# A change to a kernel

A Trainium2 kernel in raw Bass. Each change is traced through the code before it is run; then its result is given, and at the end why.

## The inputs

From the reference program:

~~~python
kernel_name = 'mk_prb_d1_jaxref_r4_0d889c'
_drawn_inputs = setup_inputs
def setup_inputs(seed: int=0):
    np.random.seed(seed)
    _w = jnp.asarray
    def _L0_attn_setup():
        import jax, jax.numpy as jnp
        import numpy as np
        B, S, E, H = (2, 512, 512, 16)
        NOPE, ROPE, VD = (128, 64, 128)
        QH = NOPE + ROPE
        LORA = 128
        ROPE_THETA = 10000.0
        EPS = 1e-06
        def _rope(xp, cos, sin):
            d2 = xp.shape[-1] // 2
            x1, x2 = (xp[..., :d2], xp[..., d2:])
            return jnp.concatenate([x1 * cos - x2 * sin, x2 * cos + x1 * sin], axis=-1)
        key = jax.random.key(seed)
        ks = jax.random.split(key, 5)
        sd = lambda n: 1.0 / np.sqrt(n)
        return {'x': jax.random.normal(ks[0], (B, S, E), jnp.float32), 'wq': jax.random.normal(ks[1], (E, H * QH), jnp.float32) * sd(E), 'wkv_a': jax.random.normal(ks[2], (E, LORA + ROPE), jnp.float32) * sd(E), 'wkv_b': jax.random.normal(ks[3], (LORA, H * (NOPE + VD)), jnp.float32) * sd(LORA), 'wo': jax.random.normal(ks[4], (H * VD, E), jnp.float32) * sd(H * VD), 'kv_norm_scale': jnp.ones((LORA,), jnp.float32)}
    _L0_attn_in = _L0_attn_setup()
    def _L0_ffn_setup():
        import math
        import jax, jax.numpy as jnp
        import numpy as np
        DIM = 512
        RANK = 8
        B, T = (4, 1024)
        def _orthogonal(key, n):
            a = jax.random.normal(key, (n, n), dtype=jnp.float32)
            q, r = jnp.linalg.qr(a)
            q = q * jnp.sign(jnp.diagonal(r))[None, :]
            return q
        key = jax.random.key(seed)
        kx, kf = jax.random.split(key)
        x = jax.random.normal(kx, (B, T, DIM), dtype=jnp.float32)
        fkeys = jax.random.split(kf, RANK)
        factors = jnp.stack([_orthogonal(fkeys[r], DIM) * (r + 1) ** (-0.5) for r in range(RANK)])
        bias = jnp.zeros((DIM,), dtype=jnp.float32)
        return {'x': x, 'factors': factors, 'bias': bias}
    _L0_ffn_in = _L0_ffn_setup()
    _d = {'L0_attn_x': _L0_attn_in['x'], 'L0_attn_wq': _L0_attn_in['wq'], 'L0_attn_wkv_a': _L0_attn_in['wkv_a'], 'L0_attn_wkv_b': _L0_attn_in['wkv_b'], 'L0_attn_wo': _L0_attn_in['wo'], 'L0_attn_kv_norm_scale': _L0_attn_in['kv_norm_scale'], 'L0_ffn_factors': _L0_ffn_in['factors'], 'L0_ffn_bias': _L0_ffn_in['bias']}
    _x0 = _d['L0_attn_x']
    _d['L0_attn_x'] = jax.random.normal(jax.random.fold_in(jax.random.key(seed), 1), (1, 2048, 512), dtype=_x0.dtype)
    del _x0
    return _d
def setup_inputs(seed=0):
    import zlib
    import numpy as np
    out = dict(_drawn_inputs(seed))
    spreads = {'L0_attn_kv_norm_scale': (1.0, 0.2), 'L0_ffn_bias': (0.0, 0.1)}
    factors = {}
    for name, (base, spread) in spreads.items():
        noise = np.random.default_rng([zlib.crc32(name.encode()), seed]).standard_normal(out[name].shape)
        drawn = base * np.exp(spread * noise) if base else spread * noise
        out[name] = jnp.asarray(drawn.astype(out[name].dtype))
    for name, factor in factors.items():
        out[name] = (out[name] * factor).astype(out[name].dtype)
    return out
~~~

## The kernel

This version passes the check below. Parts that the changes do not touch are left out, as marked.

~~~python
from contextlib import ExitStack
import numpy as np
import concourse.bass as bass
from concourse import mybir
F32, F32R = mybir.dt.float32, mybir.dt.float32r
F16, BF16 = mybir.dt.float16, mybir.dt.bfloat16
ALU = mybir.AluOpType
ACT = mybir.ActivationFunctionType
AX_X = mybir.AxisListType.X
P = 128
S, E, H = 2048, 512, 16
NOPE, ROPE, VD, LORA, RANK = 128, 64, 128, 128, 8
QH, HALF = NOPE + ROPE, ROPE // 2
CH = 512
NT, NC, KE, QT = S // P, S // CH, E // P, CH // P
# ... lines 16 to 26 left out
NU = NC * H
PAIRS = tuple(QT * c // 2 + n for c in (ORDER[0],) + tuple(range(NC - 1)) for n in range(QT // 2))
FFN = tuple(QT * c + t for c in ORDER for t in range(QT))
FFN_UNITS = (H - 4,) + tuple(k * H + 4 for k in range(1, NC))
ADDS = NF - KE
SQUARED = 1 + ADDS // QT
SBANKS, OB, MB = 4, 4, 5
MBANKS = 3
NEX, NST = 4, 8
def chunk(i):
    return ORDER[i // H]
def tile(n):
    return 2 * PAIRS[n // 2] + n % 2
def both(p):
    return slice(2 * PAIRS[p], 2 * PAIRS[p] + 2)
def pieces(c, r):
    w = [CH] * c + [(r + 1) * P]
    if c and r == 0:
        w[c - 1:] = [CH - P, 2 * P]
    return [(sum(w[:p]), n) for p, n in enumerate(w)]
GTILES = tuple(range(3, 14, 2))
FIRST = [sum(QT * (chunk(m) + 1) for m in range(i)) for i in range(NU + 1)]
PIECES = FIRST[NU]
def piece(i, r, p):
    return FIRST[i] + r * (chunk(i) + 1) + p
def shrink(c):
    return 2.0 ** -(24 + (0, 1, 2, 2)[c])
def score_bank(n):
    return n % (SBANKS + 1) if n < FIRST[1] else (n + 1) % SBANKS
def bank_before(n):
    return max(m for m in range(max(0, n - SBANKS - 1), n) if score_bank(m) == score_bank(n))
def rows_done(R):
    i, r = divmod(R, QT)
    return piece(i, r, chunk(i)) + 1
def pe_at(e):
    return (e - 1, 0) if e % H == 0 else (e - 2, 3)
def value_tiles(i, r):
    if not 1 <= i <= NU or i == NU - 2:
        return range(0)
    n = QT * (chunk(i - 1) + 1)
    c = chunk(i) if i < NU else 0
    cuts = (0, n, n, n, n) if i == NU else (0, 0, 0, 0, n) if c == 0 else (0, 0, 0, n // 2, n) if c == 1 else (0, 0, n // 3, 2 * n // 3, n)
    return range(cuts[r], cuts[r + 1])
def fills(i, r):
    out = []
    if i == 0:
        out += [[("tq", 1), ("tkv", 1), ("sq1", 2)], [("wabs", 1), ("nrm", 2), ("wpe", 2)],
                [("tq", 2), ("tkv", 2), ("q", 1), ("wpe_low", 2)], [("wabs", 2)]][r]
    if r == 0:
        if 1 <= i < NU - 1:
            out.append(("q", i + 1))
        if 1 <= i <= H:
            out.append(("nv", i - 1))
        if i == SQUARED + 1:
            out.append(("nf", 0))
# ... lines 82 to 95 stand in the diff
            out.append(("tq", i + 2))
        if i // H == NC - 1 and i + 1 < NU and (i + 1) % H:
            out.append(("parts", i + 1))
    if i in FFN_UNITS:
        out.append(("ffn", FFN_UNITS.index(i) * QT + r))
    if r == 1:
        if i and i % 2 == 0 and i + 2 < H:
            out += [("wpe", i + 2), ("tq", i + 2)]
        if i and i + 2 <= H + 2:
            out.append(("tkv", i + 2))
        if 1 <= i <= H:
            out += [("wo", i - 1), ("wo_low", i - 1)]
        if H <= i < NU - 1:
            out.append(("den", i - 1))
        if i // H < NC - 1 and i + 1 < NU and (i + 1) % H:
            out.append(("parts", i + 1))
        if i % 2 and i + 3 < H:
            out += [("sk", i + 3), ("sqp", i + 3)]
    if r == 2 and i and i % 2 == 0 and i + 2 < H:
        out.append(("wpe_low", i + 2))
# ... lines 116 to 122 stand in the diff
            out.append(("wvo", i - 1))
        if i and i + 2 < H:
            out.append(("wabs", i + 2))
        if i + 1 < NU and (i + 1) % H == 0:
            out.append(("parts", i + 1))
        if i % 2 and i + 3 < H:
            out += [("sq0", i + 3), ("sqk", i + 3)]
        if 4 <= i + 3 <= H + 2:
            out.append(("sv", i + 3))
    if r == 3:
        if 1 <= i < H:
            out.append(("den", i - 1))
        if i < H:
            out += [("sqv", i), ("sqo", i)]
        if i % 2 and i + 3 < H:
            out.append(("sq1", i + 3))
    if 1 <= i < SQUARED:
        out.append(("fac", KE + (i - 1) * QT + r))
    for n, kind in enumerate(("sqf", None, "ffh", "ffl")):
        if i == SQUARED + n and kind:
            out.append((kind, r))
    for k in range(NC):
        if i == (k * H + 1 if k else 0):
            out.append(("bias", k * QT + r))
    return out
IN_BANKS = ("q", "pe", "tkv", "wvo", "tq", "wabs", "out", "ffn")
SOON = {"nv": 0, "nf": 1, "out": 2, "tq": 3, "q": 4, "nrm": 5}
def bank_order():
    pre = []
    for t in range(NT + 8):
        if t < NT:
            pre.append(("xt", t))
        if t == 1:
            pre.append(("na", 0))
        if t % 2 == 0 and 0 <= t - 8 < NT:
            pre.append(("kT", t // 2 - 4))
        if t == 7:
            pre.append(("nrm", 0))
        if t == 11:
            pre += [("tq", 0), ("tkv", 0)]
        if t == 12:
            pre.append(("pe", 0))
        if t == 14:
            pre.append(("wabs", 0))
        if t == NT + 1:
            pre.append(("q", 0))
    body = [k for i in range(NU + 2) for r in range(QT) for k in fills(i, r) if k[0] in IN_BANKS or k == ("nrm", 2)]
    return pre, body
def build(nc, x, wq, wkv_a, wkv_b, wo, kvs, factors, bias, rope_t, rope_n, out):
    ctx = ExitStack()
    with ctx:
        def sb(name, shape, dt):
            return ctx.enter_context(nc.sbuf_tensor(name, shape, dt))
        kTh = sb("kTh", [P, S], F16)
        kTl = sb("kTl", [P, S], F16)
# ... lines 178 to 220 left out
        rden = sb("rden", [P, 2, QT], F32)
# ... lines 222 to 230 left out
        ps = ctx.enter_context(nc.psum_tensor("ps", [P, 8, CH], F32))
# ... lines 232 to 246 left out
        acc_st = st[:, :, :, :, :].rearrange("p s t a n -> p (s t a n)").bitcast(F32).rearrange(
            "p (c t n) -> p c t n", c=2, t=QT)
        wa_f = vH[:, :, :].rearrange("p t n -> p (t n)").bitcast(F32)[:, 0:KE * QH].rearrange(
            "p (k n) -> p k n", k=KE)
        xn = ex
        wA_d = nc.dram_tensor("w_abs", [H, P, 2, E], F16).ap()
        wV_d = nc.dram_tensor("w_vo", [H, P, 2, E], F16).ap()
        wP_d = nc.dram_tensor("w_pe", [H // 2, P, 2, E], F16).ap()
        xT_d = nc.dram_tensor("x_t", [NC - 1, P, 2 * KE, CH], F16).ap()
        names = [
            "p_tq", "p_tkv", "p_wabs", "p_wvo", "p_xt", "p_kva", "p_kT", "p_ffn", "p_pe", "p_q", "p_out",
            "p_s", "p_pv", "p_na", "p_nf", "p_nrm", "p_nv",
            "a_sqv", "a_sqo", "a_r4", "a_r8", "a_sqa", "a_sqp", "a_sq0", "a_sq1", "a_sqk", "a_sqf", "a_wa", "a_sd", "a_xn", "a_xt", "a_sq", "a_rms", "a_kk", "a_kT", "a_ff", "a_wpe", "a_wo",
            "a_q", "a_parts", "a_o", "a_exp", "a_pH",
            "v_wa", "v_bn", "v_var", "v_rstd", "v_nmr", "v_xt", "v_rr", "v_kva",
            "v_kT", "v_ff", "v_scl", "v_na", "v_lat", "v_nf", "v_fstep", "v_fsc", "v_nrm",
            "v_nv", "v_vroot", "v_vw", "v_vinv", "v_vsc", "v_w2", "v_rd",
            "v_fourth", "v_prod", "v_root", "v_inv", "v_tau", "v_scale", "v_tq_hi", "v_tq", "v_tkv_hi", "v_tkv", "v_wabs_hi", "v_wabs", "v_wvo_hi",
            "v_wvo", "v_wpe", "v_wo", "v_q", "v_pe",
            "v_rm", "v_nm", "v_ffn", "v_ts", "v_den", "v_o", "v_out", "v_max",
            "g_zero", "g_const", "g_xn", "g_sk", "g_sv", "g_fac", "g_bias", "g_rot", "g_parts", "g_pL", "g_kk", "g_vH", "g_vL",
            "d_wq0", "d_wq1", "d_wo", "d_wp", "d_wk0", "d_wk1", "d_wk2", "d_wk3", "d_wv0", "d_wv1", "d_scl", "d_tab", "d_x0", "d_xb", "d_x1", "d_x2", "d_x3", "d_x4", "d_x5", "d_x6", "d_x7", "d_w", "d_wa", "d_bias",
            "d_ropen", "d_f0", "d_f1", "d_xTs", "d_bias2", "d_acc", "d_xT", "d_out",
            "d_sA0", "d_sA1", "d_sV0", "d_sV1", "d_sP", "d_lA0", "d_lA1", "d_lV0", "d_lV1", "d_lP"]
        names += [f"d_pT{n}" for n in range(NST)]
        z = {n: ctx.enter_context(nc.semaphore("s_" + n)) for n in names}
        pre_uses, body_uses = bank_order()
        NPRE = len(pre_uses)
        uses = pre_uses + body_uses
        use = {k: n for n, k in enumerate(uses)}
        bank_of = [[MB, MB + 1, MB + 2, OB][n % 4] if n < NPRE else MB + (n - NPRE) % MBANKS
                   for n in range(len(uses))]
        def f(ap):
            return ap.bitcast(F32)
        def bank(key):
            return ps[:, bank_of[use[key]], :]
        def norm_sums(kind, n):
            if (kind, n) in use:
                return bank((kind, n))[:, 0:4]
            return ps[:, OB, {"nrm": slice(0, 4), "nv": slice(4, 6), "nf": slice(8, 12)}[kind]]
        def by4(ap):
            return ap.rearrange("p (k n) -> p k n", k=KE)
        def latent_bank(p2):
            return ps[:, p2 % SBANKS, 0:2 * QH].rearrange("p (t n) -> p t n", t=2)
        def x_part(c, hl):
            return (xT if c == ORDER[0] else early[c])[:, hl, :, :]
        def x_tile(t, hl):
            return x_part(t // QT, hl)[:, :, (t % QT) * P:(t % QT + 1) * P]
        def x_in(t):
            c = t // QT
            if c in ORDER[:2]:
                return acc[:, ORDER.index(c), t % QT, :]
            return acc_st[:, c, t % QT, :]
        def residual(t):
            return acc[:, ORDER.index(t // QT) % 2, t % QT, :]
# ... lines 302 to 308 stand in the diff
            return z[f"d_pT{n % NST}"], 16 * (n // NST + 1)
        def pair(i):
            return i % H // 2
        def kv_cols(m):
            return slice(0 if m < H else P, 2 * P if m >= 3 else P)
        block = ctx.enter_context(nc.Block())
        @block.tensor
        def _(e):
            def three(o, a, b, first=True, last=True):
                e.matmul(o, a[0], b[0], start=first, stop=False)
                e.matmul(o, a[0], b[1], start=False, stop=False)
                return e.matmul(o, a[1], b[0], start=False, stop=last)
            def count(key):
                return key[1] // 2 + 1 if key[0] in ("pe", "nrm") else key[1] + 1
            def free_bank(key):
                n = use[key]
                before = [m for m in range(max(0, n - 8), n) if bank_of[m] == bank_of[n]]
                if before:
                    e.wait_ge(z["v_" + uses[before[-1]][0]], count(uses[before[-1]]))
                return bank(key)
            def outputs_bank_left():
                last = [k for k, b in zip(pre_uses, bank_of) if b == OB][-1]
                e.wait_ge(z["v_" + last[0]], count(last))
            def wq_transpose(h):
                b = free_bank(("tq", h))
                e.wait_ge(z[f"d_wq{h % 2}"], 16 * (h // 2 + 1))
                for k4 in range(KE):
                    ins = e.transpose(b[:, k4 * P:(k4 + 1) * P], wsq[:, h % 2, k4, :], ident[:, :])
                ins.then_inc(z["p_tq"], 1)
            def kv_transpose(m):
                b = free_bank(("tkv", m))
                if m < H:
                    e.wait_ge(z["g_sk"], m // 2 + 1)
                    ins = e.transpose(b[:, 0:P], wsk[:, m % 4, :], ident[:, :])
                if m >= 3:
                    e.wait_ge(z["g_sv"], m - 2)
                    ins = e.transpose(b[:, P:2 * P], wsv[:, m % 2, :], ident[:, :])
                ins.then_inc(z["p_tkv"], 1)
            def norm(key, ready, columns):
                if key in use:
                    free_bank(key)
                elif key == ("nv", 0):
                    e.wait_ge(z["a_exp"], 1 + max(n for n in range(FIRST[1]) if score_bank(n) == OB))
                elif key[0] == "nv":
                    e.wait_ge(z["v_o"], key[1])
                for name in ready:
                    e.wait_ge(z[name], count(key))
                e.matmul(norm_sums(*key)[:, 0:columns.shape[-1]], ones[:, :], columns, start=True, stop=True).then_inc(
                    z["p_" + key[0]], 1)
            def w_abs(h):
                b = free_bank(("wabs", h))
                e.wait_ge(z["v_tq"], h + 1)
                e.wait_ge(z["v_tkv"], h + 1)
                for k4 in range(KE):
                    cols = slice(k4 * P, (k4 + 1) * P)
# ... lines 364 to 400 left out
            def ffn(n):
                b = free_bank(("ffn", n))
                t = FFN[n]
                if n == 0:
                    e.wait_ge(z["v_ff"], KE)
                for k4 in range(KE):
                    x4 = [xT[:, a, k4, (t % QT) * P:(t % QT + 1) * P] for a in range(2)]
                    ins = three(b, x4, [ff[:, a, k4, :] for a in range(2)], k4 == 0, k4 == KE - 1)
                ins.then_inc(z["p_ffn"], 1)
            def q_latent(i):
                b = free_bank(("q", i))
                if i < H:
                    e.wait_ge(z["v_wabs"], i + 1)
                else:
                    e.wait_ge(z[f"d_lA{i % 2}"], 16 * ((i - H) // 2 + 1))
                    if i % H == 0:
                        e.wait_ge(z["d_xT"], 32 * (i // H))
                for k4 in range(KE):
                    ins = three(b, [wA[:, i % 2, a, k4 * P:(k4 + 1) * P] for a in range(2)],
                                [xT[:, a, k4, :] for a in range(2)], k4 == 0, k4 == KE - 1)
                ins.then_inc(z["p_q"], 1)
            def q_rope(i):
                b = free_bank(("pe", i))
                if i < H:
                    e.wait_ge(z["v_wpe"], i // 2 + 1)
                else:
                    e.wait_ge(z["d_lP"], 16 * ((i - H) // 2 + 1))
                for k4 in range(KE):
                    ins = three(b, [wP[:, a, k4 * P:(k4 + 1) * P] for a in range(2)],
                                [xT[:, a, k4, :] for a in range(2)], k4 == 0, k4 == KE - 1)
                ins.then_inc(z["p_pe"], 1)
            def scores(i, r, p):
                n = piece(i, r, p)
                k0, keys = pieces(chunk(i), r)[p]
                b = s_bank(n)[:, 0:keys]
                qs, ks = slice(r * P, (r + 1) * P), slice(k0, k0 + keys)
                if n > SBANKS:
                    e.wait_ge(z["a_exp"], bank_before(n) + 1)
                if n == SBANKS:
                    outputs_bank_left()
                if n < SBANKS:
                    e.wait_ge(z["v_kva"], NP - SBANKS + 1 + n)
                    e.wait_ge(z["a_kk"], NP - SBANKS + 1 + n)
                if i == 0 and r == 0 and p < NC - 1:
                    e.wait_ge(z["v_kT"], (p + 2) * QT // 2)
                if r == 0 and p == 0:
                    e.wait_ge(z["v_q"], i + 1)
                e.matmul(b, q[:, i % 2, 0, qs], kTh[:, ks], start=True, stop=False)
                e.matmul(b, q[:, i % 2, 0, qs], kTl[:, ks], start=False, stop=False)
                e.matmul(b, q[:, i % 2, 1, qs], kTh[:, ks], start=False, stop=False)
                if r == 0 and p == 0:
                    e.wait_ge(z["g_parts"], 2 * i + 2)
                e.matmul(b, q[:, i % 2, 2, qs], kRh[:, ks], start=False, stop=False)
                e.matmul(b, q[:, i % 2, 2, qs], kRl[:, ks], start=False, stop=True).then_inc(z["p_s"], 1)
# ... lines 455 to 462 stand in the diff
                    e.wait_ge(z["v_nv"], i + 1)
                    e.wait_ge(z["v_nrm"], min(i + 3, H) // 2 + (i + 3 < H))
                    if i == SQUARED:
                        e.wait_ge(z["v_nf"], 1)
                for j in part:
                    n0 = max(0, j - QT * c) * P
                    for r in range(n0 // P, QT):
                        for p, (k0, keys) in enumerate(pieces(c, r)):
                            if k0 <= j * P < k0 + keys and (j * P == k0 or j == part.start):
                                e.wait_ge(*landed(piece(i, r, p)))
                    ins = three(values_bank(i)[:, n0:], [vH[:, j, :], vL[:, j, :]],
                                [pT[:, i % 2, 2 * j + a, n0:] for a in range(2)], j == 0, j == tiles - 1)
                if part.stop == tiles:
                    ins.then_inc(z["p_pv"], 1)
            def head_output(n):
                i, t = divmod(n, QT)
                b = free_bank(("out", n))
                e.wait_ge(z["v_o"], i + 1)
                if i < H:
                    e.wait_ge(z["v_wvo"], i + 1)
                else:
                    e.wait_ge(z[f"d_lV{i % 2}"], 16 * ((i - H) // 2 + 1))
                three(b, [oT[:, i % 2, a, t * P:(t + 1) * P] for a in range(2)],
                      [wV[:, i % 2, a, :] for a in range(2)]).then_inc(z["p_out"], 1)
            def fill(kind, n):
                if kind == "q":
                    q_latent(n)
                elif kind == "pe":
                    q_rope(n)
                elif kind == "pv":
                    values(*n)
                elif kind == "out":
                    head_output(n)
                elif kind == "wvo":
                    w_vo(n)
                elif kind == "tq":
                    wq_transpose(n)
                elif kind == "tkv":
                    kv_transpose(n)
                elif kind == "wabs":
                    w_abs(n)
                elif kind == "ffn":
                    ffn(n)
                elif kind == "nrm":
                    norm((kind, n), ("a_sqp", "a_sq0", "a_sq1", "a_r8"), nrm[:, :])
                elif kind == "nv":
                    norm((kind, n), ("a_sqv", "a_sqo"), nv[:, :])
                elif kind == "nf":
                    e.wait_ge(z["a_sqf"], KE)
                    norm((kind, n), (), nrf[:, :])
            e.wait_ge(z["g_const"], 1)
            for t in range(NT + 8):
                if t < NT:
                    transpose_x(t)
# ... lines 517 to 536 left out
            for i in range(NU + 2):
                for r in range(QT):
                    if i < NU:
                        for p in range(2 if i == 0 and r == 0 else 0, chunk(i) + 1):
# ... lines 541 to 544 left out
        def _(e):
# ... lines 546 to 649 left out
            def exps(i, r, p):
                n = piece(i, r, p)
                k0, keys = pieces(chunk(i), r)[p]
# ... lines 653 to 658 left out
                e.activation(ex[:, n % NEX, 0:keys], s_bank(n)[:, 0:keys], ACT.Exp,
                             bias=nm[:, (i * QT + r) % 4:(i * QT + r) % 4 + 1], scale=scales[:, pair(i), 2:3],
                             accum_out=ssum[:, i % 2, r, p:p + 1]).then_inc(z["a_exp"], 1)
            def high_parts(i, r, p):
                n = piece(i, r, p)
                k0, keys = pieces(chunk(i), r)[p]
                if n >= NST:
                    e.wait_ge(*landed(n - NST))
                e.wait_ge(z["a_exp"], n + 1)
                e.activation(stage(n, keys)[:, :, 0, :], ex[:, n % NEX, 0:keys].rearrange("p (t n) -> p t n", n=P),
                             ACT.Copy).then_inc(z["a_pH"], 1)
            def read_output(i):
                e.wait_ge(z["p_pv"], i + 1)
                if i >= 2:
                    e.wait_ge(z["p_out"], (i - 1) * QT)
                e.activation(oT[:, i % 2, 0, :], values_bank(i), ACT.Copy, scale=shrink(chunk(i))).then_inc(z["a_o"], 1)
            def fill(kind, n):
# ... lines 676 to 679 left out
                elif kind == "pv":
                    if n[1].stop == QT * (chunk(n[0]) + 1):
                        read_output(n[0])
# ... lines 683 to 742 left out
            for i in range(NU + 2):
                for r in range(QT):
                    last = chunk(i) if i < NU else -1
                    soon = last == 0 and r == 3 and i % 2
                    for kind, n in fills(i, r):
                        if soon and kind == "pv" and n[0] < NU - 2:
# ... lines 749 to 760 left out
                    for kind, n in fills(i, r):
                        if soon and kind == "pv" and n[0] < NU - 2:
# ... lines 763 to 766 left out
        def _(e):
# ... lines 768 to 871 left out
            def kv_transpose(m):
                b = bank(("tkv", m))
                parts = []
                if m < H:
                    e.wait_ge(z["v_w2"], m // 2 + 1)
                    parts.append((slice(0, P), scales[:, m // 2, 1:2]))
                if m >= 3:
                    e.wait_ge(z["v_vw"], m - 2)
                    parts.append((slice(P, 2 * P), vsc[:, m - 3, 0:1]))
# ... lines 881 to 965 left out
            def maxima(i, r, p):
                n = piece(i, r, p)
                c = chunk(i)
                k0, keys = pieces(c, r)[p]
                b = s_bank(n)[:, 0:keys]
# ... lines 971 to 973 left out
                if p < c:
                    e.tensor_reduce(m, b, AX_X, ALU.max).then_inc(z["v_max"], 1)
                else:
                    e.tensor_tensor_reduce(out=b, in0=b, in1=cmask[:, CH - keys:CH], scale=1.0, scalar=NEG,
                                           op0=ALU.add, op1=ALU.max, accum_out=m).then_inc(z["v_max"], 1)
            def row_max(i, r):
                c = chunk(i)
                R = i * QT + r
                m = gm[:, R % 4, 0:1]
                e.wait_ge(z["v_max"], piece(i, r, c) + 1)
                if c:
                    m = rm[:, R % 4:R % 4 + 1]
                    e.tensor_reduce(m, gm[:, R % 4, 0:c + 1], AX_X, ALU.max).then_inc(z["v_rm"], 1)
                    e.wait_ge(z["v_rm"], min(R + 1, QT * H * (NC - 1)))
                if R >= 4:
                    e.wait_ge(z["a_exp"], rows_done(R - 4))
                if i < H and r == 0:
                    e.wait_ge(z["v_scale"], i // 2 + 1)
                e.tensor_scalar(nm[:, R % 4:R % 4 + 1], m, scales[:, pair(i), 3:4], head[:, 0:1], ALU.mult,
                                ALU.add).then_inc(z["v_nm"], 1)
            def denominators(i):
                c = chunk(i)
                s = ssum[:, i % 2, :, 0:c + 1]
                e.wait_ge(z["a_exp"], FIRST[i + 1])
                e.tensor_reduce(tsum[:, i % 2, :], s, AX_X, ALU.add).then_inc(z["v_ts"], 1)
                e.wait_ge(z["v_ts"], i + 1)
                e.reciprocal(rtmp[:, i % 2, :], tsum[:, i % 2, :]).then_inc(z["v_rd"], 1)
                e.wait_ge(z["v_rd"], i + 1)
                if i < H:
                    e.wait_ge(z["v_vsc"], i + 1)
                e.scalar_tensor_tensor(out=rden[:, i % 2, :], in0=rtmp[:, i % 2, :], scalar=1.0 / (WS * shrink(c)),
                                       in1=vsc[:, i % H, 2:3].broadcast_to([P, QT]), op0=ALU.mult,
                                       op1=ALU.mult).then_inc(z["v_den"], 1)
            def read_output(i):
                e.wait_ge(z["a_o"], i + 1)
                e.scalar_tensor_tensor(out=oT[:, i % 2, 1, :], in0=values_bank(i), scalar=shrink(chunk(i)), in1=oT[:, i % 2, 0, :],
                                       op0=ALU.mult, op1=ALU.subtract).then_inc(z["v_o"], 1)
            def head_output(n):
                i, t = divmod(n, QT)
                k = i // H
                a = acc[:, k % 2, t, :]
                if i % H == 0:
                    e.wait_ge(z["g_bias"], k * QT + t + 1)
                if i == FFN_UNITS[k] - 1:
                    e.wait_ge(z["v_ffn"], k * QT + t + 1)
                if n >= QT:
                    e.wait_ge(z["v_out"], n - QT + 1)
                e.wait_ge(z["v_den"], i + 1)
                e.wait_ge(z["p_out"], n + 1)
                e.scalar_tensor_tensor(out=a, in0=bank(("out", n)), scalar=rden[:, i % 2, t:t + 1], in1=a,
                                       op0=ALU.mult, op1=ALU.add).then_inc(z["v_out"], 1)
            def fill(kind, n):
                if kind == "q":
                    q_latent(n)
                elif kind == "pe":
# ... lines 1029 to 1034 stand in the diff
                    w_vo(n)
                elif kind == "tq":
                    wq_transpose(n)
                elif kind == "tkv":
                    kv_transpose(n)
                elif kind == "wabs":
                    w_abs(n)
                elif kind == "wpe_low":
                    w_pe(n)
                elif kind == "ffn":
                    ffn(n)
                elif kind == "nrm":
                    scale_pair(n)
                elif kind == "nv":
                    scale_value(n)
                elif kind == "nf":
                    scale_factors()
                elif kind == "ffl":
                    factors_low(n)
                elif kind == "wo_low":
                    w_o(n)
            norm_stats(0)
            for t in range(-4, NT + 8):
                if t % 2 == 0 and 0 <= t - 4 < NT:
                    latent((t - 4) // 2)
                if t == 7:
                    scale_pair(0)
                if 1 <= t < NT:
                    transpose_x(t)
                if t == 12:
                    q_rope(0)
                if t % 2 == 0 and 0 <= (t + 4) // 2 < NP:
                    norm_scale((t + 4) // 2)
                if t == -2:
                    transpose_x(0)
                    scale_latent()
                if t in (NT + 4, NT + 6):
                    maxima(0, 0, (t - NT - 4) // 2)
                if t % 2 == 0 and 0 <= t - 8 < NT:
                    keys((t - 8) // 2)
                if t % 2 == 0 and (t + 6) // 2 < NP:
                    norm_stats((t + 6) // 2)
                if t == -2:
                    e.wait_ge(z["a_wa"], 1)
                    e.scalar_tensor_tensor(out=wa[:, 1, :, :], in0=wa_f, scalar=lat[:, 0:1], in1=wa[:, 0, :, :],
                                           op0=ALU.mult, op1=ALU.subtract).then_inc(z["v_wa"], 1)
                if t == 4:
                    e.wait_ge(z["d_scl"], 16)
                    e.tensor_scalar(scl[:, 1:2], scl[:, 0:1], 1.0 / VS, None, ALU.mult).then_inc(z["v_scl"], 1)
                if t == 9:
                    w_pe(0)
                if t == 11:
                    wq_transpose(0)
                    kv_transpose(0)
                if t == NT - 1:
                    w_abs(0)
                if t == NT + 1:
                    q_latent(0)
            for i in range(NU + 2):
                for r in range(QT):
                    if i < NU:
# ... lines 1096 to 1105 stand in the diff
                        if (kind, n) != ("q", 1):
                            fill(kind, n)
        @block.gpsimd
        def _(e):
            def factor(i):
                k4, n = i % KE, i - KE
                if n == 0:
                    e.wait_ge(z["d_w"], 16 * KE)
                e.wait_ge(z[f"d_f{n % 2}"], 16 * (n // 2 + 1))
                if n >= KE:
                    e.wait_ge(z["g_fac"], n - KE + 1)
                e.tensor_tensor(fsum[:, k4, :], fsum[:, k4, :], fland[:, n % 2, :], ALU.add).then_inc(z["g_fac"], 1)
            def values_high(p2):
                e.wait_ge(z["a_kk"], p2 + 1)
                e.tensor_copy(vH[:, both(p2), :], kt[p2 % 4][:, :, 0:LORA]).then_inc(z["g_vH"], 1)
            def values_low(p2):
                e.wait_ge(z["g_vH"], p2 + 1)
                e.tensor_tensor(vL[:, both(p2), :], kt[p2 % 4][:, :, 0:LORA], vH[:, both(p2), :],
                                ALU.subtract).then_inc(z["g_vL"], 1)
            def turned_keys(p2):
                turned = kt[p2 % 4][:, :, P:2 * P].rearrange("p t (a d n) -> p t a d n", a=2, d=2)
                e.wait_ge(z["v_kva"], p2 + 1)
                for d in (1, 0):
                    ins = e.tensor_tensor(turned[:, :, :, d, :], turned[:, :, :, 0, :], ktmp[:, p2 % 4, :, :, :],
                                          ALU.add)
                ins.then_inc(z["g_kk"], 1)
            def add_bias(n):
                a = residual(FFN[n])
                if n == 0:
                    e.wait_ge(z["d_bias"], 16)
                    e.wait_ge(z["a_xn"], NT - len(GTILES))
                elif n == QT:
                    e.wait_ge(z["d_bias2"], 16)
                if n >= 2 * QT and n % QT == 0:
                    e.wait_ge(z["d_acc"], 16 * (n // QT - 1))
                e.tensor_tensor(a, a, biasb if n < QT else wso[:, :], ALU.add).then_inc(z["g_bias"], 1)
            def scale_keys(i):
                e.wait_ge(z["d_scl"], 16)
                for n in range(2):
                    e.wait_ge(z[f"d_wk{i % 4 + n}"], 16 * (i // 4 + 1))
                w = wsk[:, i % 4:i % 4 + 2, :].rearrange("p a n -> p (a n)")
                e.tensor_tensor(w, w, scl[:, 0:1].broadcast_to([P, 2 * P]), ALU.mult).then_inc(z["g_sk"], 1)
            def scale_values(m):
                e.wait_ge(z["v_scl"], 1)
                e.wait_ge(z[f"d_wv{m % 2}"], 16 * ((m - 1) // 2))
                e.tensor_tensor(wsv[:, m % 2, :], wsv[:, m % 2, :], scl[:, 1:2].broadcast_to([P, P]), ALU.mult).then_inc(
                    z["g_sv"], 1)
            def q_rope(i):
                e.wait_ge(z["v_pe"], i // 2 + 1)
                e.tensor_tensor(rot[:, 0, :], rot[:, 0, :], rot[:, 1, :], ALU.add).then_inc(z["g_rot"], 1)
            def rope_parts(i):
                e.wait_ge(z["a_parts"], i + 1)
                if i == 0:
                    e.wait_ge(z["g_rot"], 1)
                    e.wait_ge(z["g_kk"], NP - 1)
                else:
                    r = 2 if i % H == 0 else 1 if i < (NC - 1) * H else 0
                    e.wait_ge(z["g_pL"], piece(i - 1, r, chunk(i - 1)) + 1)
# ... lines 1164 to 1176 left out
            def low_parts(i, r, p):
                n = piece(i, r, p)
                k0, keys = pieces(chunk(i), r)[p]
# ... lines 1180 to 1215 left out
            for i in range(NU + 1):
                for r in range(QT):
                    if i < NU:
                        for p in range(chunk(i) + 1):
# ... lines 1220 to 1234 left out
        def _(e):
# ... lines 1236 to 1302 left out
            def load_vo(i):
                if i < H + 2:
                    e.wait_ge(z[f"d_sV{i % 2}"], 16 * (H // 2))
                e.wait_ge(z["p_out"], (i - 1) * QT)
                e.dma_start(wV[:, i % 2, :, :], wV_d[i % H]).then_inc(z[f"d_lV{i % 2}"], 16)
# ... lines 1308 to 1326 left out
                e.wait_ge(z["v_xt"], QT * (c + 2))
                e.dma_start(xT_d[c], early[c].rearrange("p a k n -> p (a k) n")).then_inc(z["d_xTs"], 16)
            def store_output(k, t):
                e.wait_ge(z["v_out"], (k * H + H - 1) * QT + t + 1)
                row = ORDER[k] * CH + t * P
                e.dma_start(out[row:row + P, :], acc[:, k % 2, t, :]).then_inc(z["d_out"], 16)
            def transpose(i, r, p):
                n = piece(i, r, p)
                k0, keys = pieces(chunk(i), r)[p]
                if r == 0 and p == 0:
                    if i < 2:
                        e.wait_ge(z["d_xTs"], 16 * (NC - 1))
                    if i >= 2:
                        e.wait_ge(z["p_pv"], i - 1)
                e.wait_ge(z["g_pL"], n + 1)
                e.dma_start_transpose(
                    pT[:, i % 2, 2 * (k0 // P):2 * (k0 + keys) // P, r * P:(r + 1) * P],
                    stage(n, keys).rearrange("p t a n -> p (t a n)")).then_inc(landed(n)[0], 16)
            load_x(0)
            load_x(1)
            e.dma_start(wa_f, wkv_a.rearrange("(k p) n -> p k n", p=P)).then_inc(z["d_wa"], 16)
            e.dma_start(scl[:, 0:1], kvs.rearrange("(p a) -> p a", a=1)).then_inc(z["d_scl"], 16)
            load_x(2)
            load_x(3)
            for m in range(2):
                load_wk(m)
                load_wq(m)
            e.dma_start(ropen[:, :, :, :], rope_n).then_inc(z["d_ropen"], 16)
            load_x(4)
            load_x(5)
            load_wp(0)
            load_x(6)
            load_x(7)
            load_wk(2)
            load_wk(3)
            load_wv(3)
            load_table(ORDER[0])
            load_bias(biasb, "d_bias")
            load_wo(0)
            load_wk(4)
            store_chunk(0)
            load_wq(2)
            load_wp(2)
            store_chunk(1)
            store_chunk(2)
            store_abs(0)
            store_pe(0)
            load_wq(3)
            for i in range(NU + 2):
                k, h = divmod(i, H)
                for r in range(QT):
                    if r == 2:
                        if 1 <= i < H:
                            load_wo(i)
                        if i + 5 < H:
# ... lines 1382 to 1387 stand in the diff
                    if r == 0:
                        if 4 <= i + 3 <= H + 2:
                            load_wv(i + 3)
                        if 1 <= i and i + 1 < H:
# ... lines 1392 to 1398 stand in the diff
                        load_abs(i + 3)
                    if r == 3 and 1 <= i <= H:
                        store_vo(i - 1)
                    if r == 3 and i % 2 == 0 and i + 2 < H:
                        store_pe(i + 2)
                        if i + 4 < H:
                            load_wp(i + 4)
                    if i == 0 and r >= 2:
                        for n in range(KE):
                            if r == 2 or n < 2:
                                load_factor((r - 2) * KE + n)
                    if 1 <= i and KE + (i - 1) * QT + r + 2 < NF:
                        load_factor(KE + (i - 1) * QT + r + 2)
                    if r == 2 and i % 2 and H <= i + 3 < NU:
                        load_pe(i + 3)
                    if r == 1 and h == H - 3 and k + 1 < NC:
                        e.wait_ge(z["v_pe"], (k + 1) * H // 2)
                        load_table(ORDER[k + 1])
                    if r == 0 and h == H - 2 and k + 1 < NC:
                        load_chunk(k + 1)
                    if r == 3 and h == 4 and 2 <= k + 1 < NC:
                        load_residual(k + 1)
                    if r == 2 and i == H:
                        e.wait_ge(z["v_wo"], H)
                        load_bias(wso[:, :], "d_bias2")
                    if h == 1 and k >= 1:
                        store_output(k - 1, r)
            e.wait_ge(z["d_out"], 16 * NT)
            for n in range(NST):
                e.wait_ge(z[f"d_pT{n}"], 16 * len(range(n, PIECES, NST)))
            e.wait_ge(z["d_sA0"], 16 * (H // 2))
            e.wait_ge(z["d_sV0"], 16 * (H // 2))
def rope_tables():
    inv = (1.0 / np.float32(10000.0) ** (np.arange(0, ROPE, 2, dtype=np.float32) / np.float32(ROPE)))
    ang = (np.arange(S, dtype=np.float32)[:, None] * inv.astype(np.float32)).astype(np.float32)
    cos, sin = np.cos(ang), np.sin(ang)
    by_row = np.empty((P, 2, S), np.float32)
    cos, sin = cos * np.float32(BACK), sin * np.float32(BACK)
    by_row[:, 0] = np.tile(cos.T, (4, 1))
    by_row[:, 1] = np.concatenate([-sin.T, -sin.T, sin.T, sin.T])
    by_pos = np.stack([cos, -sin, sin], 1).reshape(NT, P, 3, HALF).transpose(1, 0, 2, 3)
    return by_row, np.ascontiguousarray(by_pos)
def kernel(L0_attn_x, L0_attn_wq, L0_attn_wkv_a, L0_attn_wkv_b, L0_attn_wo, L0_attn_kv_norm_scale,
           L0_ffn_factors, L0_ffn_bias):
    import concourse.bacc as bacc
    from concourse.bass_utils import run_bass_kernel_spmd
    rope_t, rope_n = rope_tables()
    arrays = {"x": np.ascontiguousarray(L0_attn_x).reshape(S, E), "wq": L0_attn_wq, "wkv_a": L0_attn_wkv_a,
              "wkv_b": L0_attn_wkv_b, "wo": L0_attn_wo, "kvs": L0_attn_kv_norm_scale,
              "factors": L0_ffn_factors, "bias": L0_ffn_bias, "rope_t": rope_t, "rope_n": rope_n}
    arrays = {n: np.ascontiguousarray(a) for n, a in arrays.items()}
    nc = bacc.Bacc("TRN2", target_bir_lowering=False, num_devices=1,
                   dynamic_dma_scratch_size=1024)
    ins = [nc.dram_tensor(n + "_in", a.shape, F32, kind="ExternalInput").ap() for n, a in arrays.items()]
# ... lines 1453 to 1456 left out
~~~

## The check

Each version is built for the chip and then run in the instruction-level simulator with its race detector on. The run must end, and the outputs must be finite and agree with the reference within bounds. A version can fail by a data race, a semaphore race, a deadlock, NaN or inf, wrong values, a read of memory that it has not written, or a refusal by the build. The simulator fills memory that was never written with NaN and refuses most reads of bytes that still belong to an earlier tile.

## Change 1, to the kernel above

~~~diff
--- before.py
+++ after.py
@@ -82,14 +82,16 @@
         if i and i % 2 == 0 and i + 2 < H:
             out.append(("nrm", i + 2))
     if i == NU and r == 0:
+        out += [("pv", (i - 1, value_tiles(i, r))), ("den", i - 1)]
+    if i == NU - 1 and r == 3:
+        out.append(("den", i - 1))
+        out.append(("pv", (i - 2, range(QT * (chunk(i - 2) + 1)))))
+        out += [("out", (i - 3) * QT + t) for t in range(QT // 2, QT)]
         out.append(("pv", (i - 1, value_tiles(i, r))))
-    if i == NU - 1 and r == 3:
-        out.append(("pv", (i - 2, range(QT * (chunk(i - 2) + 1)))))
-        out += [("out", (i - 3) * QT + t) for t in range(QT // 2, 2 * QT)]
-        out += [("den", i - 1), ("den", i)]
+        out += [("out", (i - 2) * QT + t) for t in range(2 * QT)]
     elif i == NU - 2 and r == 3:
         out += [("out", (i - 2) * QT + t) for t in range(QT // 2)]
-    elif 2 <= i and i not in (NU - 2, NU - 1):
+    elif 2 <= i and i not in (NU - 2, NU - 1, NU):
         out.append(("out", (i - 2) * QT + r))
     if r == 0:
         if i % 2 and i + 2 < H:
@@ -116,7 +118,7 @@
     for e in range(2, NU, 2):
         if (i, r) == pe_at(e):
             out.append(("pe", e))
-    if value_tiles(i, r) and i < NU:
+    if value_tiles(i, r) and i < NU - 1:
         out.append(("pv", (i - 1, value_tiles(i, r))))
     if r == 2:
         if 1 <= i <= H:
@@ -302,7 +304,7 @@
         def s_bank(n):
             return ps[:, score_bank(n), :]
         def values_bank(i):
-            return ps[:, OB, :] if i < NU - 1 else s_bank(piece(i, 0, 0))
+            return ps[:, OB, :] if i < NU - 2 else s_bank(piece(NU - 1, NU - 1 - i, 0))
         def stage(n, keys):
             return st[:, n % NST, 0:keys // P, :, :]
         def landed(n):
@@ -455,8 +457,10 @@
             def values(i, part):
                 c = chunk(i)
                 tiles = QT * (c + 1)
-                if part.start == 0 and 0 < i < NU - 1:
+                if part.start == 0 and 0 < i < NU - 2:
                     e.wait_ge(z["v_o"], i)
+                elif part.start == 0 and i >= NU - 2:
+                    e.wait_ge(z["a_exp"], piece(NU - 1, NU - 1 - i, 0) + 1)
                 elif part.start == 0 and i == 0:
                     e.wait_ge(z["g_vL"], NP)
                 if part.start == 0 and i < H:
@@ -1029,6 +1033,9 @@
                     q_rope(n)
                 elif kind == "out":
                     head_output(n)
+                elif kind == "pv":
+                    if n[0] >= NU - 3:
+                        read_output(n[0])
                 elif kind == "den":
                     denominators(n)
                 elif kind == "wvo":
@@ -1096,10 +1103,8 @@
                         for p in range(2 if i == 0 and r == 0 else 0, chunk(i) + 1):
                             maxima(i, r, p)
                         row_max(i, r)
-                    if r == (3 if i == NU - 1 else 0) and 2 <= i <= NU:
+                    if r == 0 and 2 <= i < NU - 1:
                         read_output(i - 2)
-                    if (i, r) == (NU, 1):
-                        read_output(i - 1)
                     if (i, r) == (0, 3):
                         q_latent(1)
                     for kind, n in sorted(fills(i, r), key=lambda work: SOON.get(work[0], len(SOON)) if 1 <= i < H else 0):
@@ -1382,6 +1387,8 @@
                             load_wk(i + 5)
                         if i + 4 < H:
                             load_wq(i + 4)
+                    if (i, r) == (NU - 1, QT - 1):
+                        load_vo(i - 1)
                     if i < NU:
                         for p in range(chunk(i) + 1):
                             transpose(i, r, p)
@@ -1392,7 +1399,7 @@
                             store_abs(i + 1)
                     if (i, r) == (0, 2):
                         store_abs(1)
-                    if r == (3 if i == NU - 1 else 0):
+                    if r == 0 and i != NU - 1:
                         if H <= i - 1 < NU:
                             load_vo(i - 1)
                     if r == 1 and H <= i + 3 < NU:
~~~

### Trace

1. The diff, hunk by hunk.
 - `fills`, tail: at (NU, 0) it emits `pv` NU-1 and `den` NU-1. At (NU-1, 3) it emits `den` NU-2, `pv` NU-3, two outputs of head NU-4, `pv` NU-2, then eight outputs. Buffers: `rden`, `oT`, `acc`, the output banks.
 - `fills`, `value_tiles`: the generic `pv` is now limited to i < NU-1.
 - `values_bank`: units NU-2 and NU-1 take score banks.
 - `values` on TensorE: the `v_o` wait becomes an `a_exp` wait for those two units.
 - Vector `fill`: a `pv` case calls `read_output` for units from NU-3 on.
 - Vector loop: `read_output(i - 2)` now runs at r == 0 for 2 <= i < NU-1 only.
 - Sync queue: `load_vo(62)` now comes before the transposes of (63, 3), instead of after them. Semaphores: `p_out`, `d_lV0`.

2. Constants. NC = 4 and H = 16, so NU = 64. ORDER's line is left out, but `PAIRS` begins with ORDER[0] and then takes range(NC-1), so ORDER[0] = 3. `min(R + 1, QT * H * (NC - 1))` on `v_rm`, with the reduction done only when c is nonzero, puts chunk 0 last. Units 48 to 63 therefore have one piece per r and four value tiles. Pieces total 64 * (4+3+2+1) = 640, so FIRST[63] = 636.

3. The output list. At (62, 3): outputs 240 and 241 (head 60, t = 0, 1). At (63, 3), in order: den 62, pv 61 over range(4), outputs 242 and 243 (head 60, t = 2, 3), pv 62 over value_tiles(63, 3) = range(0, 4), then outputs 244 to 251 (heads 61 and 62). At (64, 0): pv 63 over range(0, 4), den 63. At i = 65: outputs 252 to 255. Each head is emitted once, and the `pv` of 62 is not doubled because the generic line now stops at i < 63. Counts hold.

4. Banks. Do the new value banks collide with live scores? `score_bank(n)` is (n + 1) % 4 here. Pieces 636, 637, 638, 639 take banks 1, 2, 3, 0. Unit 63's values take piece 636's bank, 1; unit 62's take piece 637's bank, 2. Values 62 wait for `a_exp` >= 638, so exp 637 has read bank 2, and that exp follows its row maximum through `nm`. Values 63 wait for `a_exp` >= 637. No later piece uses either bank. Closed.

5. Does `oT` get overwritten early? ScalarE's `read_output(62)` waits for `p_out` >= 61*4 = 244, so head 60's matmuls have finished with `oT[:, 0]`. `read_output(63)` waits for 248, covering head 61. The Vector half waits for `a_o`, which follows. Closed.

6. Can the new order deadlock? TensorE runs values 61, outputs 242, 243, values 62, outputs 244 onward. Vector runs den 62, read 61, outputs 242, 243, read 62, outputs 244 onward. Values 61 wait for `v_o` >= 61, supplied by `read_output(60)` at (62, 0). Output 244 needs `v_o` >= 62, from read 61, which Vector issues earlier. The sync queue's `load_vo(62)` waits for `p_out` >= 244, met by output 243, which needs nothing from the transposes of (63, 3); head 62's weights need `d_lV0` >= 16*((62-16)//2+1) = 384, given by that load. `load_vo(63)` at (64, 0) waits for 248, met by output 247. Transpose (63, 0) waits for `p_pv` >= 62, from values 61, whose inputs were transposed in unit 61. No cycle appears in the printed lines.

7. Now `den`, moved to the head of the list. The buffer is `rden = sb("rden", [P, 2, QT], F32)`: two slots, indexed by `i % 2`. `denominators(62)` ends with `out=rden[:, i % 2, :]`, so it writes all four columns of slot 0 and increments `v_den` to 63. Who still needs slot 0? Head 60 also maps to 60 % 2 = 0. Its outputs 240 and 241 were consumed at (62, 3), but 242 and 243 follow den 62 in the new list.

8. Does the Vector loop reorder them? `sorted(fills(i, r), key=... if 1 <= i < H else 0)` gives every entry key 0 at i = 63. The sort is stable, so den 62 runs first, then `read_output(61)`, then `head_output(242)`. In the old list the two `den` entries came after outputs 242 to 247, so head 60's last two tiles still found their own reciprocals.

9. What orders the read in `head_output(242)` against that write? The lines are `e.wait_ge(z["v_den"], i + 1)` with i = 60, that is `v_den` >= 61, reached by den 60 back in unit 61; `e.wait_ge(z["v_out"], n - QT + 1)`, that is 239; and `p_out` >= 243. None needs `v_den` = 63. TensorE's output 242 asks for `v_o` >= 61, raised in unit 62, so no path through another engine carries den 62's completion. The intervening `read_output(61)` waits for `a_o` >= 62, which comes from ScalarE after `p_pv`, also independent of `v_den`.

10. Is same-queue order enough for this read after write? The Trainium skill's VectorE page says the drain does not make a same-engine read after write safe, and reports a stale per-partition scalar operand when no semaphore stands between; it also says an intervening op removed the staleness when measured. Here one op intervenes, yet no semaphore orders the pair. The code itself guards such dependent pairs: `v_ts` before the reciprocal, `v_rd` before the product, `v_den` before its proper consumer. So writer den 62 and reader output 242, on `rden[:, 0, 2]`, are an unguarded overlap, and output 243 likewise on `rden[:, 0, 3]`.

11. The values as well. If the write lands first, rows 256 to 511 of chunk 0 have head 60's contribution divided by head 62's denominators: finite but wrong. If the read came first, the result would be right. The value error is thus a consequence of the same misplaced write.

12. The neighbouring slot. Den 63 writes `rden[:, 1, :]` at (64, 0), after outputs 244 to 247 of head 61 in the queue, and head 63 waits for `v_den` >= 64. Outputs 248 to 251 wait for `v_den` >= 63. Only head 60's last two tiles are exposed.

13. Weighing. Banks, `oT`, the weight load and the wait graph all close. The fault present on every schedule is den 62 writing slot 0 ahead of head 60's outputs 242 and 243, whose wait for 61 is stale. With the race detector on, the expected first report is a data race on `rden`, raised during the run before outputs are compared; wrong values are the second candidate if same-queue order is accepted.

Verdict before the run: it fails with a data race (chance of passing: 4 in 100).

### Result

The version failed with a data race.

~~~text
RaceCondition: Single-core race (core 0)
READ(rden) without proper synchronization with prior op WRITE(rden) which is DVE instruction #2543, but this READ is only synchronized with DVE instructions through #2542.
Prior Instruction I-20874 : DVE TensorScalarPtr wait:S[s_v_rd]>=63 out=[dt.float32@rden_set:[[8, 128], [1, 4]]] in=[dt.float32@rtmp_set:[[8, 128], [1, 4]], 512, dt.float32@vsc_set+44:[[48, 128], [0, 4]]] op0=AluOpType.mult reverse0=False op1=AluOpType.mult reverse1=False apply_transpose=False is_tensor_scalar_addr=False is_scalar_tensor_tensor=True is_tensor_tensor_scan=False negate_second_output=False  update:S[s_v_den]++1
Current Instruction I-20880 : DVE TensorScalarPtr wait:S[s_p_out]>=243 out=[dt.float32@acc_set+3072:[[4096, 128], [1, 512]]] in=[dt.float32@ps_set+2560:[[4096, 128], [1, 512]], dt.float32@rden_set+2:[[8, 128], [1, 1]], dt.float32@acc_set+3072:[[4096, 128], [1, 512]]] op0=AluOpType.mult reverse0=False op1=AluOpType.add reverse1=False apply_transpose=False is_tensor_scalar_addr=False is_scalar_tensor_tensor=True is_tensor_tensor_scan=False negate_second_output=False  update:S[s_v_out]++1
~~~

## Trying a fix

Steps 7 to 10 found this fault. DVE instruction #2543, I-20874, is the product of den 62 (`v_rd` >= 63); I-20880 is output 242 (`p_out` >= 243), synchronized only through #2542. Den 62 must follow outputs 242 and 243 but precede output 248.

~~~diff
--- before.py
+++ after.py
@@ -85,7 +85,7 @@
         out += [("pv", (i - 1, value_tiles(i, r))), ("den", i - 1)]
     if i == NU - 1 and r == 3:
-        out.append(("den", i - 1))
         out.append(("pv", (i - 2, range(QT * (chunk(i - 2) + 1)))))
         out += [("out", (i - 3) * QT + t) for t in range(QT // 2, QT)]
+        out.append(("den", i - 1))
         out.append(("pv", (i - 1, value_tiles(i, r))))
         out += [("out", (i - 2) * QT + t) for t in range(2 * QT)]
~~~

Outputs 242 and 243 now read den 60's values. Den 62's product waits for its own reciprocal, which follows both outputs in the Vector queue, so the overwrite is ordered too. Outputs 248 to 251 wait for `v_den` >= 63. Den 62 needs only the exponentials of unit 62, so it adds no cycle. Slot 1 is written by den 63 only after output 247. The left-out ScalarE loop and the new value banks could still hide a second fault. Chance of passing: 88 in 100.

The patched version passed the check.

The run confirms that moving `den` 62 behind outputs 242 and 243 removes the race and that no second fault showed in the check; the patched version was not run on a chip. The patch cures the fault. It gives up the place of `den` 62 at the head of the (63, 3) list, ahead of values 61, and keeps the rest of the change. The forecast's doubt about the left-out ScalarE loop brought out no fault.

## Why change 1 failed

The rule that decides the case comes from the message: a Vector read of bytes that an earlier Vector instruction wrote needs a wait that covers that write or an explicit drain between the two, even with an operation in between. Before the change both `den` entries of the (63, 3) list came after outputs 242 to 247, so slot 0 still held head 60's factors when outputs 242 and 243 read it, and a wait for `v_den` >= 61 was enough. In the changed order a wait for `v_den` >= 63 before output 242 would order the pair, but the two outputs would then read head 62's factors; the write itself has to come after them.

A chip would probably be harmed too. The Trainium skill's PSUM page describes the Vector queue as strict FIFO, and the write comes first, so head 60's last two tiles would be scaled by head 62's factors (not run).

The trace in hindsight. The forecast was right. Steps 7 to 9 decided it, and they hold: slot 0 shared by heads 60 and 62, the stable sort at i = 63, and the wait left at 61. Step 1 errs on one point: in `values` the old `v_o` wait covered only `0 < i < NU - 1`, so unit NU-1 had none, and its `a_exp` wait is new rather than a replacement. Step 10's doubt, whether one intervening operation satisfies the checker, is settled: the checker still objects. Step 2 inferred ORDER[0] from `PAIRS` and the place of chunk 0 from the `v_rm` count, because the line of `ORDER` is left out. Step 6 rests partly on loops left out, and the patched version's pass supports its finding of no deadlock. Step 11's values were not run.

To carry over. When a producer is moved earlier in a work list and its buffer has two slots by `i % 2`, check that the new write is ordered after every consumer of the unit two before, because a monotone wait for the older count does not hold back the newer write.
